# Per-token score shift for groups 1–3 moved from VectorE to ScalarE and GpSimd with a folded hi/lo operand, and the softmax normaliser's mask replaced by a cleared reciprocal buffer

A Trainium2 kernel in raw Bass, reviewed for correctness before it was run.

## The reference

~~~python
import numpy as np
import jax
import jax.numpy as jnp
def _softmax(x, axis=-1):
    return jax.nn.softmax(x, axis=axis)
def _gelu(x):
    return jax.nn.gelu(x, approximate=True)
def _silu(x):
    return jax.nn.silu(x)
def _sigmoid(x):
    return jax.nn.sigmoid(x)
def _layernorm(x, axis=-1, eps=1e-05):
    m = jnp.mean(x, axis=axis, keepdims=True)
    v = jnp.var(x, axis=axis, keepdims=True)
    return (x - m) / jnp.sqrt(v + eps)
def _scatter_add(tgt, idx, src, axis=0):
    return tgt.at[idx].add(src)
def _segment_sum(src, seg, n):
    return jax.ops.segment_sum(src, seg, n)
kernel_name = 'mk_xattn_seq_d1_seqx_r2_7e8176'
def setup_inputs(seed: int=0):
    np.random.seed(seed)
    _w = jnp.asarray
    def _rec_inputs():
        import jax
        import jax.numpy as jnp
        _rk = jax.random.key(seed)
        x = -0.000125 + 0.9999 * jax.random.normal(jax.random.fold_in(_rk, 1), (16, 100, 512), jnp.float32)
        _lenS = 100 - jax.random.randint(jax.random.fold_in(_rk, 7), (16,), 0, max(1, 100 // 4) + 1, jnp.int32)
        _lenS2 = 722 - jax.random.randint(jax.random.fold_in(_rk, 8), (16,), 0, max(1, 722 // 4) + 1, jnp.int32)
        _ctx_512P = jax.random.normal(jax.random.fold_in(_rk, 11), (16, 16, 256), jnp.float32)
        _ctx_512c = jax.random.dirichlet(jax.random.fold_in(_rk, 511), 0.3 * jnp.ones((16,), jnp.float32), (16, 722))
        _ctx_512t = jnp.einsum('bsk,bkd->bsd', _ctx_512c, _ctx_512P)
        _ctx_512t = _ctx_512t * jax.lax.rsqrt(jnp.mean(jnp.square(_ctx_512t)) + 1e-12) * 0.953939
        ctx_512 = 0.000227908 + 0.99994 * (_ctx_512t + 0.3 * jax.random.normal(jax.random.fold_in(_rk, 611), (16, 722, 256), jnp.float32))
        return (x, ctx_512)
    x, ctx_512 = _rec_inputs()
    def _L0_xattn_setup():
        import jax, jax.numpy as jnp
        import numpy as np
        B, T, E = (8, 2048, 512)
        M, L = (128, 256)
        EPS = 1e-06
        key = jax.random.key(seed)
        ks = jax.random.split(key, 5)
        return {'emb': jax.random.normal(ks[0], (B, T, E), dtype=jnp.float32), 'latent': jax.random.normal(ks[1], (B, M, L), dtype=jnp.float32), 'Wq': jax.random.normal(ks[2], (E, E), dtype=jnp.float32) * (1.0 / np.sqrt(E)), 'bq': jnp.zeros((E,), dtype=jnp.float32), 'Wk': jax.random.normal(ks[3], (L, E), dtype=jnp.float32) * (1.0 / np.sqrt(L)), 'bk': jnp.zeros((E,), dtype=jnp.float32), 'Wv': jax.random.normal(ks[4], (L, E), dtype=jnp.float32) * (1.0 / np.sqrt(L)), 'bv': jnp.zeros((E,), dtype=jnp.float32), 'gamma': jnp.ones((E,), dtype=jnp.float32), 'beta': jnp.zeros((E,), dtype=jnp.float32)}
    _L0_xattn_all = _L0_xattn_setup()
    _L0_xattn_in = {k: v for k, v in _L0_xattn_all.items() if k in ('Wq', 'bq', 'Wk', 'bk', 'Wv', 'bv', 'gamma', 'beta')}
    del _L0_xattn_all
    return {'x': x, 'ctx_512': ctx_512, 'L0_xattn_Wq': _L0_xattn_in['Wq'], 'L0_xattn_bq': _L0_xattn_in['bq'], 'L0_xattn_Wk': _L0_xattn_in['Wk'], 'L0_xattn_bk': _L0_xattn_in['bk'], 'L0_xattn_Wv': _L0_xattn_in['Wv'], 'L0_xattn_bv': _L0_xattn_in['bv'], 'L0_xattn_gamma': _L0_xattn_in['gamma'], 'L0_xattn_beta': _L0_xattn_in['beta']}
def reference(x, ctx_512, L0_xattn_Wq, L0_xattn_bq, L0_xattn_Wk, L0_xattn_bk, L0_xattn_Wv, L0_xattn_bv, L0_xattn_gamma, L0_xattn_beta):
    import jax
    import jax.numpy as jnp
    def _L0_xattn_ref(emb, latent, Wq, bq, Wk, bk, Wv, bv, gamma, beta):
        import jax, jax.numpy as jnp
        import numpy as np
        B, T, E = (8, 2048, 512)
        M, L = (128, 256)
        EPS = 1e-06
        q = jnp.einsum('bte,ef->btf', emb, Wq) + bq
        k = jnp.einsum('bml,le->bme', latent, Wk) + bk
        v = jnp.einsum('bml,le->bme', latent, Wv) + bv
        scale = 1.0 / jnp.sqrt(jnp.asarray(E, dtype=q.dtype))
        w = jnp.einsum('bte,bme->btm', q, k) * scale
        w = jax.nn.softmax(w, axis=1)
        pred = jnp.einsum('btm,bme->bte', w, v)
        x = pred + emb
        mu = jnp.mean(x, axis=-1, keepdims=True)
        var = jnp.var(x, axis=-1, keepdims=True)
        return (x - mu) * jax.lax.rsqrt(var + EPS) * gamma + beta
    x = _L0_xattn_ref(x, ctx_512, L0_xattn_Wq, L0_xattn_bq, L0_xattn_Wk, L0_xattn_bk, L0_xattn_Wv, L0_xattn_bv, L0_xattn_gamma, L0_xattn_beta)
    return x
_drawn_inputs = setup_inputs
def setup_inputs(seed=0):
    import zlib
    import numpy as np
    out = dict(_drawn_inputs(seed))
    spreads = {'L0_xattn_bq': (0.0, 0.1),
     'L0_xattn_bk': (0.0, 0.1),
     'L0_xattn_bv': (0.0, 0.1),
     'L0_xattn_gamma': (1.0, 0.2),
     'L0_xattn_beta': (0.0, 0.1)}
    factors = {}
    for name, (base, spread) in spreads.items():
        noise = np.random.default_rng([zlib.crc32(name.encode()), seed]).standard_normal(out[name].shape)
        drawn = base * np.exp(spread * noise) if base else spread * noise
        out[name] = jnp.asarray(drawn.astype(out[name].dtype))
    for name, factor in factors.items():
        out[name] = (out[name] * factor).astype(out[name].dtype)
    return out
~~~

## The kernel before

This version passed the check below.

Parts that the change does not touch are left out, as marked.

~~~python
from contextlib import ExitStack
import concourse.bass as bass
from concourse import mybir
ALU = mybir.AluOpType
ACT = mybir.ActivationFunctionType
AX = mybir.AxisListType
F32 = mybir.dt.float32
F32R = mybir.dt.float32r
P = 128
EPS = 1e-6
CTX_ROWS = 722
MC_CHUNKS = 6
def xattn(nc, xT, x, ctxT, ctx, Wqk, Wv, bv, gamma, beta, out):
    B, T, E = x.shape
    L = Wv.shape[0]
    EC, LC = E // P, L // P
    M = CTX_ROWS
    MC = MC_CHUNKS
    MP = -(-M // MC)
    KT = ctxT.shape[2]
    ML = M - (MC - 1) * MP
    HALF = MC // 2
    GB = 4
    NG = B // GB
    GT = GB * T
    NT = -(-B * T // P)
    HEAD = B * T - (NT - 1) * P
    EH = EC // 2
    SCALE = float(E) ** -0.5
    assert HALF * T <= 512 and GT <= 512 and NG % 2 == 0 and B % 2 == 0
    with ExitStack() as stack:
        def sb(name, shape, dt=F32):
            return stack.enter_context(nc.sbuf_tensor(name, shape, dt))
        def ps(name, shape):
            return stack.enter_context(nc.psum_tensor(name, shape, F32))
        def sem(name):
            return stack.enter_context(nc.semaphore(name))
        WARM = 7
# ... lines 39 to 44 left out
        W_lo = sb("W_lo", [P, EC, L], F32R)
        u_col = sb("u_col", [P, EC])
        g_bias = sb("g_bias", [P, LC])
        bb_col = sb("bb_col", [P, 1])
        wv_in = sb("wv_in", [P, LC, E])
        Wv_hi = sb("Wv_hi", [P, LC, E], F32R)
        Wv_lo = sb("Wv_lo", [P, LC, E], F32R)
        bv_rows = sb("bv_rows", [P, E])
        gamma_rows = sb("gamma_rows", [P, E])
        beta_rows = sb("beta_rows", [P, E])
        ones = sb("ones", [P, P])
        ones_r = sb("ones_r", [P, P], F32R)
        mask = sb("mask", [P, MC])
        neg_half = sb("neg_half", [P, 1])
        xT_in = sb("xT_in", [P, NG, EC, GT])
        xT_hi = sb("xT_hi", [P, 2, EC, GT], F32R)
        xT_lo = sb("xT_lo", [P, 2, EC, GT], F32R)
        xu = sb("xu", [P, 2, GT])
        xu_hi = sb("xu_hi", [P, 2, GT], F32R)
        xu_lo = sb("xu_lo", [P, 2, GT], F32R)
        G = sb("G", [P, LC, B * T])
        c_rows = sb("c_rows", [P, B * T])
        ctxT_in = sb("ctxT_in", [P, 2, KT])
        ctx_in = sb("ctx_in", [P, 2, MC, L])
        x_in = sb("x_in", [P, 2, E])
        scores = sb("scores", [P, 2, MC * T])
        negmax = sb("negmax", [P, 2, MC])
        expo = sb("expo", [P, 2, MC * T])
        expsum = sb("expsum", [P, 2, MC])
        rall = sb("rall", [P, 2, MC])
        rinv = sb("rinv", [P, 2, MC])
        prob = sb("prob", [P, 2, MC * T])
        probsum = sb("probsum", [P, B * T])
        U_lo = sb("U_lo", [P, LC, B * T], F32R)
        wsum = sb("wsum", [P, 2])
        stats = sb("stats", [P, 2, 6])
        meanvar = sb("meanvar", [P, 2, 2])
        vareps = sb("vareps", [P, 2])
        rstd = sb("rstd", [P, 2])
# ... lines 84 to 86 left out
        ps_w = ps("ps_w", [P, 512])
        ps_c = ps("ps_c", [P, 512])
        w_in = [sem(f"w_in{c}") for c in range(EC)]
        xT_loaded = [[sem(f"xT_loaded{g}_{h}") for h in range(2)] for g in range(NG)]
# ... lines 91 to 104 left out
        wkq_step = sem("wkq_step")
        gbias_summed = sem("gbias_summed")
        Whi_set = sem("Whi_set")
        Wlo_set = sem("Wlo_set")
        u_set = sem("u_set")
        gbias_set = sem("gbias_set")
        bb_set = sem("bb_set")
        Wvhi_set = sem("Wvhi_set")
        Wvlo_set = sem("Wvlo_set")
        mask_set = sem("mask_set")
        first_xThi_set = sem("first_xThi_set")
        xThi_set = sem("xThi_set")
        xTlo_set = sem("xTlo_set")
        xu_step = sem("xu_step")
        xuhi_set = sem("xuhi_set")
        xulo_set = sem("xulo_set")
        G_summed = sem("G_summed")
        c_summed = sem("c_summed")
        G_set = sem("G_set")
        c_set = sem("c_set")
        S_done = sem("S_done")
        S_read = sem("S_read")
        negmax_set = sem("negmax_set")
        exp_done = sem("exp_done")
        rall_set = sem("rall_set")
        rinv_set = sem("rinv_set")
        prob_set = sem("prob_set")
        probsum_set = sem("probsum_set")
        U_done = sem("U_done")
        Uhi_set = sem("Uhi_set")
        Ulo_set = sem("Ulo_set")
        late_U_done = sem("late_U_done")
        late_Uhi_set = sem("late_Uhi_set")
        late_Ulo_set = sem("late_Ulo_set")
# ... lines 139 to 181 left out
        LAST = NT - 1
        EHALF = E // 2
# ... lines 184 to 195 left out
        def first_two(b):
            return b < 2
        def each_turn(turn, first, last=B):
            for b in range(first, last):
                turn(b, b % 2)
        def exists(b):
            return 0 <= b < B
        def wait_upper_x(engine, g, h):
            if g == 0 and h == 1:
                engine.wait_ge(first_xThi_set, 1)
            else:
                engine.wait_ge(xThi_set, 2 * g + h + (1 if g == 0 else 0))
        block = stack.enter_context(nc.Block())
        @block.sync
        def _(sp):
            for c in range(EC):
                sp.dma_start(wqk[:, c, :], Wqk[c]).then_inc(w_in[c], 16)
            def load_group(g):
                for h in range(2):
                    sp.dma_start(xT_in[:, g, h * EH:(h + 1) * EH, :],
                                 xT[g, h].rearrange("p (c t) -> p c t", t=GT)).then_inc(xT_loaded[g][h], 16)
            def load_ctxT(b, q):
                sp.dma_start(ctxT_in[:, q, 0:LC * M], ctxT[b, :, 0:LC * M]).then_inc(ctxT_loaded[q], 16)
# ... lines 219 to 263 left out
        def _(pe):
# ... lines 265 to 290 left out
            for e in range(EC):
                nc.tensor.matmul(banks[e][:, 0:L + 2], wq_hi[:, EC - 1, e * P:(e + 1) * P], wk_lo[:, EC - 1, :],
                                 start=False, stop=False)
                nc.tensor.matmul(banks[e][:, 0:L + 2], wq_lo[:, EC - 1, e * P:(e + 1) * P], wk_hi[:, EC - 1, :],
                                 start=False, stop=True).then_inc(W_summed, 1)
            def bias_sums():
                pe.wait_ge(wkq_step, EC)
# ... lines 298 to 301 left out
            def project(g):
                q = g % 2
                bank = ps_Y if q == 0 else ps_U
                if g == 1:
                    pe.wait_ge(u_set, EC)
                if g >= 2:
                    pe.wait_ge(G_set, g - 1)
                n = 0
                for wpart, xpart in ((W_hi, xT_hi), (W_hi, xT_lo), (W_lo, xT_hi)):
                    for e in range(EC):
                        if xpart is xT_lo and e % EH == 0:
                            pe.wait_ge(xTlo_set, 2 * g + e // EH + 1)
                        if n < EC and e % EH == 0:
                            wait_upper_x(pe, g, e // EH)
                        if g == 0 and xpart is xT_hi:
                            pe.wait_ge(Whi_set if wpart is W_hi else Wlo_set, e + 1)
                        for c in range(LC):
                            last = nc.tensor.matmul(bank[:, c, 0:GT], wpart[:, e, c * P:(c + 1) * P],
                                                    xpart[:, q, e, :], start=(n == 0), stop=(n == 3 * EC - 1))
                        n += 1
                    if g == 1 and n == EC:
                        bias_sums()
                last.then_inc(G_summed, 1)
            def sum_shift(g):
                pe.wait_ge(xuhi_set, g + 1)
                pe.wait_ge(xulo_set, g + 1)
                if g >= 1:
                    pe.wait_ge(c_set, g)
                else:
                    pe.wait_ge(onesr_set, 1)
                nc.tensor.matmul(ps_c[:, 0:GT], ones_r[:, :], xu_hi[:, g % 2, :], start=True, stop=False)
                nc.tensor.matmul(ps_c[:, 0:GT], ones_r[:, :], xu_lo[:, g % 2, :], start=False, stop=True).then_inc(c_summed, 1)
            def scores_of(b, q):
                pe.wait_ge(ctxT_loaded[q], 8 * (b - q) + 16)
                pe.wait_ge(G_set, b // GB + 1)
                if b > 0:
                    pe.wait_ge(S_read, b)
                else:
                    pe.wait_ge(scores_zeroed, 1)
                for c in range(MC):
                    for l in range(LC):
                        last = nc.tensor.matmul(ps_scores(c)[0:rows(c), :],
                                                ctxT_in[:, q, l * M + c * MP:l * M + c * MP + rows(c)],
                                                G[:, l, bass.ds(b * T, T)], start=(l == 0), stop=(l == LC - 1))
                last.then_inc(S_done, 1)
            def weighted_ctx(b, q):
                pe.wait_ge(ctx_loaded[q], 8 * (b - q) + 16)
                pe.wait_ge(prob_set, b + 1)
                if not first_two(b):
                    pe.wait_ge(Ulo_set, b - 1)
                else:
                    pe.wait_ge(G_set, NG)
                for l in range(LC):
                    for c in range(MC):
                        last = nc.tensor.matmul(ps_U[:, q, l * T:(l + 1) * T],
                                                ctx_in[0:rows(c), q, c, l * P:(l + 1) * P],
                                                prob[0:rows(c), q, c * T:(c + 1) * T], start=(c == 0), stop=(c == MC - 1))
                last.then_inc(U_done, 1)
            def weight_sum(j):
# ... lines 361 to 363 left out
                nc.tensor.matmul(ps_w[0:tile_rows(j), 0:1], probsum[0:MP, tokens(j)], ones[0:MP, 0:1],
                                 start=True, stop=True).then_inc(wsum_done, 1)
            def values(j):
                q = j % 2
# ... lines 368 to 377 left out
                last.then_inc(Y_done, 1)
            def turn(b, q):
                if exists(b):
                    scores_of(b, q)
# ... lines 382 to 391 left out
            project(2)
            scores_of(1, 1)
            project(3)
            turn(2, 0)
            sum_shift(1)
            pe.wait_ge(Wvhi_set, 1)
            pe.wait_ge(Wvlo_set, 1)
            turn(3, 1)
            turn(4, 0)
            sum_shift(2)
            each_turn(turn, 5, 11)
            sum_shift(3)
            each_turn(turn, 11)
            def late_U(n):
                b, l = late_parts[n]
                pe.wait_ge(ctx_loaded[b % 2], 8 * (b - b % 2) + 16)
                pe.wait_ge(prob_set, b + 1)
                if n < 2:
                    pe.wait_ge(Ulo_set, B - 3 + l)
                else:
                    pe.wait_ge(late_Ulo_set, n - 1)
                for c in range(MC):
                    last = nc.tensor.matmul(ps_U[:, l, l * T:(l + 1) * T],
                                            ctx_in[0:rows(c), b % 2, c, l * P:(l + 1) * P],
                                            prob[0:rows(c), b % 2, c * T:(c + 1) * T], start=(c == 0), stop=(c == MC - 1))
                last.then_inc(late_U_done, 1)
            late_U(0)
# ... lines 419 to 437 left out
            def last_values(l, h):
                for upart, vpart in ((U_hi, Wv_hi), (U_hi, Wv_lo), (U_lo, Wv_hi)):
# ... lines 440 to 443 left out
                    done = nc.tensor.matmul(last_Y[h], upart[:, l, tokens(LAST)], vpart[:, l, halves[h]],
                                            start=(l == 0 and upart is U_hi and vpart is Wv_hi),
                                            stop=(l == LC - 1 and upart is U_lo))
                return done
            last_values(0, 0)
# ... lines 449 to 452 left out
        def _(act):
            def upper_half(g):
                q = g % 2
                if g >= 2:
                    act.wait_ge(G_summed, g - 1)
                for h in range(1 if g == 0 else 2):
                    act.wait_ge(xT_loaded[g][h], 16)
                    nc.scalar.activation(xT_hi[:, q, h * EH:(h + 1) * EH, :], xT_in[:, g, h * EH:(h + 1) * EH, :],
                                         ACT.Copy).then_inc(xThi_set, 1)
            def take_group(g):
                bank = ps_Y if g % 2 == 0 else ps_U
                act.wait_ge(G_summed, g + 1)
                for c in range(LC):
                    last = nc.scalar.activation(G[:, c, g * GT:(g + 1) * GT], bank[:, c, 0:GT], ACT.Identity,
                                                bias=g_bias[:, c:c + 1])
                last.then_inc(G_set, 1)
            def upper_shift(g):
                act.wait_ge(xu_step, EC * (g + 1))
                if g >= 2:
                    act.wait_ge(c_summed, g - 1)
                nc.scalar.activation(xu_hi[:, g % 2, :], xu[:, (EC - 1) % 2, :], ACT.Copy).then_inc(xuhi_set, 1)
            def take_shift(g):
                act.wait_ge(c_summed, g + 1)
                nc.scalar.activation(c_rows[:, g * GT:(g + 1) * GT], ps_c[:, 0:GT], ACT.Copy).then_inc(c_set, 1)
            def exponentials(b, q):
                act.wait_ge(negmax_set, b + 1)
                if not first_two(b):
                    act.wait_ge(prob_set, b - 1)
                for c in range(MC):
                    last = nc.scalar.activation(expo[0:MP, q, c * T:(c + 1) * T], scores[0:MP, q, c * T:(c + 1) * T],
                                                ACT.Exp, bias=negmax[0:MP, q, c:c + 1],
                                                accum_out=expsum[0:MP, q, c:c + 1])
                last.then_inc(exp_done, 1)
            def upper_U(b, q):
                act.wait_ge(U_done, b + 1)
                nc.scalar.activation(U_hi[:, :, batch_tokens(b)],
                                     ps_U[:, q, 0:LC * T].rearrange("p (l t) -> p l t", t=T),
                                     ACT.Copy).then_inc(Uhi_set, 1)
            def value_bias(j):
                q, n = j % 2, tile_rows(j)
                act.wait_ge(wsum_done, j + 1)
                nc.scalar.activation(wsum[0:n, q:q + 1], ps_w[0:n, 0:1], ACT.Copy).then_inc(wsum_set, 1)
                act.wait_ge(wsum_set, j + 1)
                if j >= 2:
                    act.wait_ge(resid_set, j - 1)
                nc.scalar.activation(bvw[0:n, q, :], bv_rows[0:n, :], ACT.Copy, scale=wsum[0:n, q:q + 1]).then_inc(bvw_set, 1)
            def scale_rows(j):
                q, n = j % 2, tile_rows(j)
                act.wait_ge(centred_set, j + 1)
                act.wait_ge(rstd_set, j + 1)
                if j >= 2:
                    act.wait_ge(result_set, j - 1)
                nc.scalar.activation(scaled[0:n, q, :], centred[0:n, q, :], ACT.Copy,
                                     scale=rstd[0:n, q:q + 1]).then_inc(scaled_set, 1)
            def store(j):
                act.wait_ge(result_set, j + 1)
                act.dma_start(out_rows[tokens(j), :], result[0:tile_rows(j), j % 2, :]).then_inc(out_stored[j % 2], 16)
            def turn(b, q):
                if exists(b - 3):
                    upper_U(b - 3, 1 - q)
                if tile_of(b - 3) is not None:
                    value_bias(tile_of(b - 3))
                if tile_of(b - 4) is not None:
                    scale_rows(tile_of(b - 4))
                exponentials(b, q)
                if tile_of(b - 4) is not None:
                    store(tile_of(b - 4))
            banks = [ps_S[:, 0, :], ps_S[:, 1, :], ps_U[:, 0, :], ps_U[:, 1, :]]
            act.wait_ge(consts_set, 1)
            nc.scalar.activation(ones_r[:, :], ones[:, :], ACT.Copy).then_inc(onesr_set, 1)
            for f in range(EC):
                act.wait_ge(w_in[f], 16)
                part = split_columns(f)
                nc.scalar.activation(wq_hi[:, f, part], wqT[:, f, part], ACT.Copy).then_inc(wqhi_set, 1)
            upper_half(0)
            for e in range(EC):
                act.wait_ge(W_summed, e + 1)
                nc.scalar.activation(W_hi[:, e, :], banks[e][:, 0:L], ACT.Copy, scale=SCALE).then_inc(Whi_set, 1)
            upper_half(1)
            act.wait_ge(gbias_summed, 1)
            nc.scalar.activation(g_bias[:, :], ps_w[:, 0:LC], ACT.Copy, scale=SCALE).then_inc(gbias_set, 1)
            act.wait_ge(gbias_set, 1)
            take_group(0)
            upper_half(2)
            upper_shift(0)
            take_group(1)
            upper_half(3)
            take_shift(0)
            exponentials(0, 0)
            take_group(2)
            upper_shift(1)
            act.wait_ge(wv_loaded, 16)
            nc.scalar.activation(Wv_hi[:, :, :], wv_in[:, :, :], ACT.Copy).then_inc(Wvhi_set, 1)
            exponentials(1, 1)
            take_group(3)
            act.wait_ge(rows_in, 48)
            upper_shift(2)
            upper_U(0, 0)
            exponentials(2, 0)
            take_shift(1)
            value_bias(0)
            exponentials(3, 1)
            turn(4, 0)
            take_shift(2)
            each_turn(turn, 5, 9)
            upper_shift(3)
            turn(9, 1)
            turn(10, 0)
            take_shift(3)
            each_turn(turn, 11)
            def late_upper(n):
                b, l = late_parts[n]
                act.wait_ge(late_U_done, n + 1)
                nc.scalar.activation(U_hi[:, l, batch_tokens(b)], ps_U[:, l, l * T:(l + 1) * T], ACT.Copy).then_inc(late_Uhi_set, 1)
            upper_U(B - 3, 1)
            value_bias(NT - 3)
            late_upper(0)
            value_bias(NT - 2)
            scale_rows(NT - 4)
# ... lines 572 to 576 left out
            scale_rows(NT - 2)
            act.wait_ge(last_result_set, 1)
            act.dma_start(out_rows[tokens(LAST), halves[0]], scaled[:, LAST % 2, halves[0]]).then_inc(out_stored[LAST % 2], 16)
        @block.vector
        def _(dve):
            nc.vector.memset(ones[:, :], 1.0).then_inc(consts_set, 1)
            nc.vector.memset(neg_half[:, :], -0.5).then_inc(consts_set, 1)
            for c in range(EC):
# ... lines 585 to 588 left out
                nc.vector.tensor_tensor(wk_lo[:, c, :], wkT[:, c, :], wk_hi[:, c, :].bitcast(F32),
                                        ALU.subtract).then_inc(wklo_set, 1)
                dve.wait_ge(wqhi_set, c + 1)
                nc.vector.tensor_tensor(wq_lo[:, c, part], wqT[:, c, part], wq_hi[:, c, part].bitcast(F32),
                                        ALU.subtract).then_inc(wqlo_set, 1)
            def weigh_by_bq():
                for c in range(EC):
                    if c == 0:
                        nc.vector.tensor_scalar(wkq[:, 0, :], wkT[:, 0, :], bq_col[:, 0:1], None, ALU.mult).then_inc(wkq_step, 1)
                    else:
                        dve.wait_ge(wkq_step, c)
                        nc.vector.scalar_tensor_tensor(wkq[:, c % 2, :], wkT[:, c, :], bq_col[:, c:c + 1],
                                                       wkq[:, (c - 1) % 2, :], ALU.mult, ALU.add).then_inc(wkq_step, 1)
            banks = [ps_S[:, 0, :], ps_S[:, 1, :], ps_U[:, 0, :], ps_U[:, 1, :]]
            def lower_half(g, parts=(0, 1)):
                q = g % 2
                if g >= 2:
                    dve.wait_ge(G_summed, g - 1)
                for h in parts:
                    wait_upper_x(dve, g, h)
                    nc.vector.tensor_tensor(xT_lo[:, q, h * EH:(h + 1) * EH, :], xT_in[:, g, h * EH:(h + 1) * EH, :],
                                            xT_hi[:, q, h * EH:(h + 1) * EH, :].bitcast(F32),
                                            ALU.subtract).then_inc(xTlo_set, 1)
            def weigh_by_u(g, terms=tuple(range(EC))):
                if g >= 1 and 0 in terms:
                    dve.wait_ge(xulo_set, g)
                for e in terms:
                    if e == 0:
                        nc.vector.tensor_scalar(xu[:, 0, :], xT_in[:, g, 0, :], u_col[:, 0:1], bb_col[:, 0:1],
                                                ALU.mult, ALU.add).then_inc(xu_step, 1)
                    else:
                        dve.wait_ge(xu_step, EC * g + e)
                        nc.vector.scalar_tensor_tensor(xu[:, e % 2, :], xT_in[:, g, e, :], u_col[:, e:e + 1],
                                                       xu[:, (e - 1) % 2, :], ALU.mult, ALU.add).then_inc(xu_step, 1)
            def lower_shift(g):
                dve.wait_ge(xuhi_set, g + 1)
                if g >= 2:
                    dve.wait_ge(c_summed, g - 1)
                nc.vector.tensor_tensor(xu_lo[:, g % 2, :], xu[:, (EC - 1) % 2, :],
                                        xu_hi[:, g % 2, :].bitcast(F32), ALU.subtract).then_inc(xulo_set, 1)
            def maxima(b, q):
                dve.wait_ge(c_set, b // GB + 1)
                dve.wait_ge(S_done, b + 1)
                if not first_two(b):
                    dve.wait_ge(exp_done, b - 1)
                shift = c_rows[0:MP, bass.ds(b * T, T)].unsqueeze(1).unsqueeze(1).to_broadcast([MP, 2, HALF, T])
                nc.vector.tensor_tensor(split_chunks(scores[0:MP, q, :]),
                                        ps_S[0:MP, :, 0:HALF * T].rearrange("p b (c t) -> p b c t", t=T),
                                        shift, ALU.add).then_inc(S_read, 1)
                dve.wait_ge(S_read, b + 1)
                nc.vector.tensor_reduce(negmax[0:MP, q, :], scores[0:MP, q, :].rearrange("p (c t) -> p c t", t=T),
                                        AX.X, ALU.max, negate=True).then_inc(negmax_set, 1)
            def normaliser(b, q):
                dve.wait_ge(exp_done, b + 1)
                nc.vector.reciprocal(rall[0:MP, q, :], expsum[0:MP, q, :]).then_inc(rall_set, 1)
                dve.wait_ge(rall_set, b + 1)
                nc.vector.tensor_tensor(rinv[0:MP, q, :], rall[0:MP, q, :], mask[0:MP, :], ALU.mult).then_inc(rinv_set, 1)
            def chunk_sum(b, q):
                dve.wait_ge(prob_set, b + 1)
                nc.vector.tensor_reduce(probsum[0:MP, batch_tokens(b)], prob[0:MP, q, :].rearrange("p (c t) -> p t c", t=T),
                                        AX.X, ALU.add).then_inc(probsum_set, 1)
            def lower_U(b, q):
                dve.wait_ge(Uhi_set, b + 1)
                nc.vector.tensor_tensor(U_lo[:, :, batch_tokens(b)],
                                        ps_U[:, q, 0:LC * T].rearrange("p (l t) -> p l t", t=T),
                                        U_hi[:, :, batch_tokens(b)].bitcast(F32), ALU.subtract).then_inc(Ulo_set, 1)
            def add_residual(j):
                q, n = j % 2, tile_rows(j)
                dve.wait_ge(Y_done, j + 1)
                dve.wait_ge(resid_set, j + 1)
                nc.vector.tensor_tensor(ps_Y[0:n, q, :], ps_Y[0:n, q, :], resid[0:n, q, :], ALU.add).then_inc(y_set, 1)
            def row_stats(j):
                q, n = j % 2, tile_rows(j)
# ... lines 662 to 664 left out
            def aggregate(j):
# ... lines 666 to 668 left out
                if j >= 2:
                    dve.wait_ge(scaled_set, j - 1)
                nc.vector.tensor_scalar(vareps[0:n, q:q + 1], meanvar[0:n, q, 1:2], EPS, None, ALU.add).then_inc(vareps_set, 1)
            def centred_rows(j):
                q, n = j % 2, tile_rows(j)
                nc.vector.scalar_tensor_tensor(centred[0:n, q, :], ps_Y[0:n, q, :], meanvar[0:n, q, 0:1], gamma_rows[0:n, :],
                                               ALU.subtract, ALU.mult).then_inc(centred_set, 1)
            def centre(j):
                aggregate(j)
                centred_rows(j)
            def turn(b, q):
                j = tile_of(b - 3)
                if exists(b - 3):
# ... lines 682 to 690 left out
            dve.wait_ge(xT_loaded[0][1], 16)
            nc.vector.tensor_copy(xT_hi[:, 0, EH:, :], xT_in[:, 0, EH:, :]).then_inc(first_xThi_set, 1)
            lower_half(0)
            for e in range(EC):
                dve.wait_ge(Whi_set, e + 1)
                nc.vector.scalar_tensor_tensor(W_lo[:, e, :], banks[e][:, 0:L], SCALE, W_hi[:, e, :].bitcast(F32),
                                               ALU.mult, ALU.subtract).then_inc(Wlo_set, 1)
            for e in range(EC):
                nc.vector.tensor_scalar(u_col[:, e:e + 1], banks[e][:, L:L + 1], SCALE, None, ALU.mult).then_inc(u_set, 1)
            weigh_by_bq()
            lower_half(1)
            dve.wait_ge(wkq_step, EC)
            nc.vector.tensor_scalar(bb_col[:, :], wkq[:, (EC - 1) % 2, L:L + 1], SCALE, None, ALU.mult).then_inc(bb_set, 1)
            dve.wait_ge(bb_set, 1)
            dve.wait_ge(u_set, EC)
            nc.vector.memset(ps_scores(MC - 1), 0.0).then_inc(scores_zeroed, 1)
            weigh_by_u(0)
            lower_half(2, (0,))
            lower_shift(0)
            lower_half(2, (1,))
            dve.wait_ge(mask_set, 2)
            dve.wait_ge(scores_zeroed, 1)
            maxima(0, 0)
            lower_half(3)
            weigh_by_u(1)
            normaliser(0, 0)
            maxima(1, 1)
            chunk_sum(0, 0)
            normaliser(1, 1)
            lower_shift(1)
            weigh_by_u(2)
            maxima(2, 0)
            lower_U(0, 0)
            lower_shift(2)
            chunk_sum(1, 1)
            maxima(3, 1)
            normaliser(2, 0)
            dve.wait_ge(rows_in, 48)
            add_residual(0)
            row_stats(0)
            centre(0)
            lower_U(1, 1)
            normaliser(3, 1)
            maxima(4, 0)
            chunk_sum(2, 0)
            add_residual(1)
            row_stats(1)
            chunk_sum(3, 1)
            centre(1)
            lower_U(2, 0)
            normaliser(4, 0)
            maxima(5, 1)
            weigh_by_u(3, (0, 1))
            chunk_sum(4, 0)
            turn(6, 0)
            weigh_by_u(3, (2,))
            turn(7, 1)
            weigh_by_u(3, (3,))
            turn(8, 0)
            turn(9, 1)
            lower_shift(3)
            each_turn(turn, 10, B - 1)
            lower_U(B - 4, 0)
            normaliser(B - 2, 0)
            maxima(B - 1, 1)
            add_residual(NT - 4)
            row_stats(NT - 4)
            chunk_sum(B - 2, 0)
            aggregate(NT - 4)
            lower_U(B - 3, 1)
            normaliser(B - 1, 1)
            centred_rows(NT - 4)
            def late_lower(n):
                b, l = late_parts[n]
                dve.wait_ge(late_Uhi_set, n + 1)
                nc.vector.tensor_tensor(U_lo[:, l, batch_tokens(b)], ps_U[:, l, l * T:(l + 1) * T],
                                        U_hi[:, l, batch_tokens(b)].bitcast(F32), ALU.subtract).then_inc(late_Ulo_set, 1)
            def centred_half(j, h, done):
                q = j % 2
                nc.vector.scalar_tensor_tensor(centred[:, q, halves[h]], ps_Y[:, q, halves[h]], meanvar[:, q, 0:1],
                                               gamma_rows[:, halves[h]], ALU.subtract, ALU.mult).then_inc(done, 1)
            def scale_and_shift(j, h, done):
                q = j % 2
                nc.vector.scalar_tensor_tensor(scaled[:, q, halves[h]], centred[:, q, halves[h]], rstd[:, q:q + 1],
                                               beta_rows[:, halves[h]], ALU.mult, ALU.add).then_inc(done, 1)
            late_lower(0)
            chunk_sum(B - 1, 1)
# ... lines 778 to 791 left out
            for h in range(2):
                dve.wait_ge(last_Y_done, h + 1)
                nc.vector.tensor_tensor(last_y[h], last_Y[h], resid[:, q, halves[h]], ALU.add).then_inc(last_y_set, 1)
            dve.wait_ge(last_y_set, 2)
            nc.vector.bn_stats(stats[:, q, :], ps_Y[:, q, :]).then_inc(stats_set, 1)
# ... lines 797 to 799 left out
            dve.wait_ge(scaled_set, NT - 2)
            nc.vector.tensor_scalar(vareps[:, q:q + 1], meanvar[:, q, 1:2], EPS, None, ALU.add).then_inc(vareps_set, 1)
            nc.vector.scalar_tensor_tensor(centred[:, q, :], ps_Y[:, q, :], meanvar[:, q, 0:1], gamma_rows[:, :],
                                           ALU.subtract, ALU.mult).then_inc(centred_set, 1)
            dve.wait_ge(centred_set, NT)
            dve.wait_ge(rstd_set, NT)
            dve.wait_ge(result_set, NT - 2)
            for h in range(2):
                scale_and_shift(LAST, h, last_result_set)
        @block.gpsimd
        def _(pool):
            nc.gpsimd.memset(mask[:, :], 1.0).then_inc(mask_set, 1)
            pool.wait_ge(mask_set, 1)
            nc.gpsimd.affine_select(out=mask[:, MC - 1:MC], in_=mask[:, MC - 1:MC], compare_op=ALU.is_ge, fill=0.0,
                                    base=ML - 1, pattern=[[0, 1]], channel_multiplier=-1).then_inc(mask_set, 1)
            def probabilities(b, q):
                pool.wait_ge(rinv_set, b + 1)
                if not first_two(b):
                    pool.wait_ge(U_done, b - 1)
                    pool.wait_ge(probsum_set, b - 1)
                nc.gpsimd.tensor_tensor(prob[0:MP, q, :].rearrange("p (c t) -> p c t", t=T),
                                        expo[0:MP, q, :].rearrange("p (c t) -> p c t", t=T),
                                        rinv[0:MP, q, :].unsqueeze(2).to_broadcast([MP, MC, T]),
                                        ALU.mult).then_inc(prob_set, 1)
            def residual(j):
                q, n = j % 2, tile_rows(j)
                pool.wait_ge(x_loaded[q], 16 * (j // 2) + 16)
                pool.wait_ge(bvw_set, j + 1)
                if j >= 2:
                    pool.wait_ge(y_set, j - 1)
                nc.gpsimd.tensor_tensor(resid[0:n, q, :], x_in[0:n, q, :], bvw[0:n, q, :], ALU.add).then_inc(resid_set, 1)
            def inverse_deviation(j):
                q, n = j % 2, tile_rows(j)
                pool.wait_ge(vareps_set, j + 1)
                nc.gpsimd.tensor_tensor(rstd[0:n, q:q + 1], vareps[0:n, q:q + 1], neg_half[0:n, :], ALU.pow).then_inc(rstd_set, 1)
            def finish(j):
                q, n = j % 2, tile_rows(j)
                pool.wait_ge(scaled_set, j + 1)
                if j >= 2:
                    pool.wait_ge(out_stored[q], 16 * (j // 2))
                nc.gpsimd.tensor_tensor(result[0:n, q, :], scaled[0:n, q, :], beta_rows[0:n, :], ALU.add).then_inc(result_set, 1)
            def turn(b, q):
                if tile_of(b - 4) is not None:
                    inverse_deviation(tile_of(b - 4))
                if tile_of(b - 3) is not None:
                    residual(tile_of(b - 3))
                if tile_of(b - 4) is not None:
                    finish(tile_of(b - 4))
                if exists(b - 1):
                    probabilities(b - 1, 1 - q)
            pool.wait_ge(mask_set, 2)
            pool.wait_ge(consts_set, 2)
            turn(1, 1)
            pool.wait_ge(Wvhi_set, 1)
            nc.gpsimd.tensor_tensor(Wv_lo[:, :, :], wv_in[:, :, :], Wv_hi[:, :, :].bitcast(F32),
                                    ALU.subtract).then_inc(Wvlo_set, 1)
            pool.wait_ge(rows_in, 48)
            each_turn(turn, 2)
            inverse_deviation(NT - 4)
            probabilities(B - 1, 1)
            residual(NT - 3)
            residual(NT - 2)
            finish(NT - 4)
            inverse_deviation(NT - 3)
            residual(NT - 1)
            inverse_deviation(NT - 2)
            finish(NT - 3)
            finish(NT - 2)
            inverse_deviation(NT - 1)
def kernel(x, ctx_512, L0_xattn_Wq, L0_xattn_bq, L0_xattn_Wk, L0_xattn_bk, L0_xattn_Wv, L0_xattn_bv,
# ... lines 870 to 875 left out
    B, T, E = x.shape
    _, M, L = ctx.shape
    assert M == CTX_ROWS
    groups, EC = 4, E // P
    MP = -(-M // MC_CHUNKS)
    GT = B // groups * T
# ... lines 882 to 907 left out
    args = [nc.dram_tensor(n, a.shape, F32, kind="ExternalInput").ap() for n, a in arrays.items()]
    out = nc.dram_tensor("out", x.shape, F32, kind="ExternalOutput").ap()
# ... lines 910 to 912 left out
~~~

## The change

The per-token shift needs a weighted sum of `xT_in` over four chunks and 128 partitions. For groups 1 to 3, ScalarE now forms the weighted products in place, GpSimd adds them and folds 128 partitions to 64, and the fp32r upper and lower parts are stacked in one 128-partition operand so that a single matmul replaces two. Group 0 keeps the VectorE chain because its result is needed early. The normaliser writes reciprocals straight into `rinv`, whose padding rows are cleared once, so the mask and one multiply disappear.

~~~diff
--- before.py
+++ after.py
@@ -53,16 +53,18 @@
         gamma_rows = sb("gamma_rows", [P, E])
         beta_rows = sb("beta_rows", [P, E])
         ones = sb("ones", [P, P])
         ones_r = sb("ones_r", [P, P], F32R)
-        mask = sb("mask", [P, MC])
         neg_half = sb("neg_half", [P, 1])
         xT_in = sb("xT_in", [P, NG, EC, GT])
         xT_hi = sb("xT_hi", [P, 2, EC, GT], F32R)
         xT_lo = sb("xT_lo", [P, 2, EC, GT], F32R)
         xu = sb("xu", [P, 2, GT])
-        xu_hi = sb("xu_hi", [P, 2, GT], F32R)
-        xu_lo = sb("xu_lo", [P, 2, GT], F32R)
+        xu_hi = sb("xu_hi", [P, GT], F32R)
+        xu_lo = sb("xu_lo", [P, GT], F32R)
+        xu_fold = sb("xu_fold", [P // 2, GT])
+        xu_upper = sb("xu_upper", [P // 2, GT])
+        xu_parts = sb("xu_parts", [P, 2, GT], F32R)
         G = sb("G", [P, LC, B * T])
         c_rows = sb("c_rows", [P, B * T])
         ctxT_in = sb("ctxT_in", [P, 2, KT])
         ctx_in = sb("ctx_in", [P, 2, MC, L])
@@ -70,9 +72,8 @@
         scores = sb("scores", [P, 2, MC * T])
         negmax = sb("negmax", [P, 2, MC])
         expo = sb("expo", [P, 2, MC * T])
         expsum = sb("expsum", [P, 2, MC])
-        rall = sb("rall", [P, 2, MC])
         rinv = sb("rinv", [P, 2, MC])
         prob = sb("prob", [P, 2, MC * T])
         probsum = sb("probsum", [P, B * T])
         U_lo = sb("U_lo", [P, LC, B * T], F32R)
@@ -110,13 +111,18 @@
         gbias_set = sem("gbias_set")
         bb_set = sem("bb_set")
         Wvhi_set = sem("Wvhi_set")
         Wvlo_set = sem("Wvlo_set")
-        mask_set = sem("mask_set")
+        rinv_cleared = sem("rinv_cleared")
         first_xThi_set = sem("first_xThi_set")
         xThi_set = sem("xThi_set")
         xTlo_set = sem("xTlo_set")
         xu_step = sem("xu_step")
+        xu_lifted = sem("xu_lifted")
+        xw_set = sem("xw_set")
+        xw_added = sem("xw_added")
+        xu_folded = sem("xu_folded")
+        parts_lo_set = sem("parts_lo_set")
         xuhi_set = sem("xuhi_set")
         xulo_set = sem("xulo_set")
         G_summed = sem("G_summed")
         c_summed = sem("c_summed")
@@ -125,9 +131,8 @@
         S_done = sem("S_done")
         S_read = sem("S_read")
         negmax_set = sem("negmax_set")
         exp_done = sem("exp_done")
-        rall_set = sem("rall_set")
         rinv_set = sem("rinv_set")
         prob_set = sem("prob_set")
         probsum_set = sem("probsum_set")
         U_done = sem("U_done")
@@ -323,15 +328,17 @@
                         bias_sums()
                 last.then_inc(G_summed, 1)
             def sum_shift(g):
                 pe.wait_ge(xuhi_set, g + 1)
-                pe.wait_ge(xulo_set, g + 1)
                 if g >= 1:
+                    pe.wait_ge(parts_lo_set, g)
                     pe.wait_ge(c_set, g)
+                    nc.tensor.matmul(ps_c[:, 0:GT], ones_r[:, :], xu_parts[:, g % 2, :], start=True, stop=True).then_inc(c_summed, 1)
                 else:
+                    pe.wait_ge(xulo_set, 1)
                     pe.wait_ge(onesr_set, 1)
-                nc.tensor.matmul(ps_c[:, 0:GT], ones_r[:, :], xu_hi[:, g % 2, :], start=True, stop=False)
-                nc.tensor.matmul(ps_c[:, 0:GT], ones_r[:, :], xu_lo[:, g % 2, :], start=False, stop=True).then_inc(c_summed, 1)
+                    nc.tensor.matmul(ps_c[:, 0:GT], ones_r[:, :], xu_hi[:, :], start=True, stop=False)
+                    nc.tensor.matmul(ps_c[:, 0:GT], ones_r[:, :], xu_lo[:, :], start=False, stop=True).then_inc(c_summed, 1)
             def scores_of(b, q):
                 pe.wait_ge(ctxT_loaded[q], 8 * (b - q) + 16)
                 pe.wait_ge(G_set, b // GB + 1)
                 if b > 0:
@@ -397,12 +404,14 @@
             pe.wait_ge(Wvhi_set, 1)
             pe.wait_ge(Wvlo_set, 1)
             turn(3, 1)
             turn(4, 0)
+            turn(5, 1)
             sum_shift(2)
-            each_turn(turn, 5, 11)
+            each_turn(turn, 6, 11)
+            turn(11, 1)
             sum_shift(3)
-            each_turn(turn, 11)
+            each_turn(turn, 12)
             def late_U(n):
                 b, l = late_parts[n]
                 pe.wait_ge(ctx_loaded[b % 2], 8 * (b - b % 2) + 16)
                 pe.wait_ge(prob_set, b + 1)
@@ -465,13 +474,33 @@
                 for c in range(LC):
                     last = nc.scalar.activation(G[:, c, g * GT:(g + 1) * GT], bank[:, c, 0:GT], ACT.Identity,
                                                 bias=g_bias[:, c:c + 1])
                 last.then_inc(G_set, 1)
+            def lift(g):
+                act.wait_ge(xw_added, 3 * g)
+                if g >= 2:
+                    act.wait_ge(xu_folded, g - 1)
+                nc.scalar.activation(xu_upper[:, :], xT_in[P // 2:P, g, 0, :], ACT.Copy).then_inc(xu_lifted, 1)
+            def products(g, terms=tuple(range(EC))):
+                if 0 in terms:
+                    act.wait_ge(bb_set, 1)
+                    act.wait_ge(u_set, EC)
+                    act.wait_ge(xTlo_set, 2 * (g + 1))
+                for e in terms:
+                    if e == 0:
+                        nc.scalar.activation(xT_in[:, g, 0, :], xT_in[:, g, 0, :], ACT.Identity, bias=bb_col[:, 0:1],
+                                             scale=u_col[:, 0:1]).then_inc(xw_set, 1)
+                    else:
+                        nc.scalar.activation(xT_in[:, g, e, :], xT_in[:, g, e, :], ACT.Copy, scale=u_col[:, e:e + 1]).then_inc(xw_set, 1)
             def upper_shift(g):
-                act.wait_ge(xu_step, EC * (g + 1))
-                if g >= 2:
-                    act.wait_ge(c_summed, g - 1)
-                nc.scalar.activation(xu_hi[:, g % 2, :], xu[:, (EC - 1) % 2, :], ACT.Copy).then_inc(xuhi_set, 1)
+                if g == 0:
+                    act.wait_ge(xu_step, EC)
+                    nc.scalar.activation(xu_hi[:, :], xu[:, (EC - 1) % 2, :], ACT.Copy).then_inc(xuhi_set, 1)
+                else:
+                    act.wait_ge(xu_folded, g)
+                    if g >= 3:
+                        act.wait_ge(c_summed, g - 1)
+                    nc.scalar.activation(xu_parts[0:P // 2, g % 2, :], xu_fold[:, :], ACT.Copy).then_inc(xuhi_set, 1)
             def take_shift(g):
                 act.wait_ge(c_summed, g + 1)
                 nc.scalar.activation(c_rows[:, g * GT:(g + 1) * GT], ps_c[:, 0:GT], ACT.Copy).then_inc(c_set, 1)
             def exponentials(b, q):
@@ -506,15 +535,17 @@
                                      scale=rstd[0:n, q:q + 1]).then_inc(scaled_set, 1)
             def store(j):
                 act.wait_ge(result_set, j + 1)
                 act.dma_start(out_rows[tokens(j), :], result[0:tile_rows(j), j % 2, :]).then_inc(out_stored[j % 2], 16)
-            def turn(b, q):
+            def turn(b, q, terms=()):
                 if exists(b - 3):
                     upper_U(b - 3, 1 - q)
                 if tile_of(b - 3) is not None:
                     value_bias(tile_of(b - 3))
                 if tile_of(b - 4) is not None:
                     scale_rows(tile_of(b - 4))
+                if terms:
+                    products(3, terms)
                 exponentials(b, q)
                 if tile_of(b - 4) is not None:
                     store(tile_of(b - 4))
             banks = [ps_S[:, 0, :], ps_S[:, 1, :], ps_U[:, 0, :], ps_U[:, 1, :]]
@@ -537,30 +568,38 @@
             upper_shift(0)
             take_group(1)
             upper_half(3)
             take_shift(0)
+            products(1)
             exponentials(0, 0)
             take_group(2)
-            upper_shift(1)
+            lift(1)
             act.wait_ge(wv_loaded, 16)
             nc.scalar.activation(Wv_hi[:, :, :], wv_in[:, :, :], ACT.Copy).then_inc(Wvhi_set, 1)
+            upper_shift(1)
             exponentials(1, 1)
             take_group(3)
+            products(2)
             act.wait_ge(rows_in, 48)
-            upper_shift(2)
             upper_U(0, 0)
             exponentials(2, 0)
             take_shift(1)
+            lift(2)
             value_bias(0)
             exponentials(3, 1)
+            upper_shift(2)
             turn(4, 0)
+            turn(5, 1, (0, 1))
             take_shift(2)
-            each_turn(turn, 5, 9)
+            turn(6, 0, (2, 3))
+            each_turn(turn, 7, 9)
+            lift(3)
+            turn(9, 1)
             upper_shift(3)
-            turn(9, 1)
             turn(10, 0)
+            turn(11, 1)
             take_shift(3)
-            each_turn(turn, 11)
+            each_turn(turn, 12)
             def late_upper(n):
                 b, l = late_parts[n]
                 act.wait_ge(late_U_done, n + 1)
                 nc.scalar.activation(U_hi[:, l, batch_tokens(b)], ps_U[:, l, l * T:(l + 1) * T], ACT.Copy).then_inc(late_Uhi_set, 1)
@@ -608,25 +647,19 @@
                     wait_upper_x(dve, g, h)
                     nc.vector.tensor_tensor(xT_lo[:, q, h * EH:(h + 1) * EH, :], xT_in[:, g, h * EH:(h + 1) * EH, :],
                                             xT_hi[:, q, h * EH:(h + 1) * EH, :].bitcast(F32),
                                             ALU.subtract).then_inc(xTlo_set, 1)
-            def weigh_by_u(g, terms=tuple(range(EC))):
-                if g >= 1 and 0 in terms:
-                    dve.wait_ge(xulo_set, g)
-                for e in terms:
-                    if e == 0:
-                        nc.vector.tensor_scalar(xu[:, 0, :], xT_in[:, g, 0, :], u_col[:, 0:1], bb_col[:, 0:1],
-                                                ALU.mult, ALU.add).then_inc(xu_step, 1)
-                    else:
-                        dve.wait_ge(xu_step, EC * g + e)
-                        nc.vector.scalar_tensor_tensor(xu[:, e % 2, :], xT_in[:, g, e, :], u_col[:, e:e + 1],
-                                                       xu[:, (e - 1) % 2, :], ALU.mult, ALU.add).then_inc(xu_step, 1)
-            def lower_shift(g):
-                dve.wait_ge(xuhi_set, g + 1)
-                if g >= 2:
-                    dve.wait_ge(c_summed, g - 1)
-                nc.vector.tensor_tensor(xu_lo[:, g % 2, :], xu[:, (EC - 1) % 2, :],
-                                        xu_hi[:, g % 2, :].bitcast(F32), ALU.subtract).then_inc(xulo_set, 1)
+            def weigh_by_u():
+                nc.vector.tensor_scalar(xu[:, 0, :], xT_in[:, 0, 0, :], u_col[:, 0:1], bb_col[:, 0:1],
+                                        ALU.mult, ALU.add).then_inc(xu_step, 1)
+                for e in range(1, EC):
+                    dve.wait_ge(xu_step, e)
+                    nc.vector.scalar_tensor_tensor(xu[:, e % 2, :], xT_in[:, 0, e, :], u_col[:, e:e + 1],
+                                                   xu[:, (e - 1) % 2, :], ALU.mult, ALU.add).then_inc(xu_step, 1)
+            def lower_shift():
+                dve.wait_ge(xuhi_set, 1)
+                nc.vector.tensor_tensor(xu_lo[:, :], xu[:, (EC - 1) % 2, :], xu_hi[:, :].bitcast(F32),
+                                        ALU.subtract).then_inc(xulo_set, 1)
             def maxima(b, q):
                 dve.wait_ge(c_set, b // GB + 1)
                 dve.wait_ge(S_done, b + 1)
                 if not first_two(b):
@@ -639,11 +672,10 @@
                 nc.vector.tensor_reduce(negmax[0:MP, q, :], scores[0:MP, q, :].rearrange("p (c t) -> p c t", t=T),
                                         AX.X, ALU.max, negate=True).then_inc(negmax_set, 1)
             def normaliser(b, q):
                 dve.wait_ge(exp_done, b + 1)
-                nc.vector.reciprocal(rall[0:MP, q, :], expsum[0:MP, q, :]).then_inc(rall_set, 1)
-                dve.wait_ge(rall_set, b + 1)
-                nc.vector.tensor_tensor(rinv[0:MP, q, :], rall[0:MP, q, :], mask[0:MP, :], ALU.mult).then_inc(rinv_set, 1)
+                nc.vector.reciprocal(rinv[0:MP, q, 0:MC - 1], expsum[0:MP, q, 0:MC - 1])
+                nc.vector.reciprocal(rinv[0:ML, q, MC - 1:MC], expsum[0:ML, q, MC - 1:MC]).then_inc(rinv_set, 1)
             def chunk_sum(b, q):
                 dve.wait_ge(prob_set, b + 1)
                 nc.vector.tensor_reduce(probsum[0:MP, batch_tokens(b)], prob[0:MP, q, :].rearrange("p (c t) -> p t c", t=T),
                                         AX.X, ALU.add).then_inc(probsum_set, 1)
@@ -703,26 +735,22 @@
             nc.vector.tensor_scalar(bb_col[:, :], wkq[:, (EC - 1) % 2, L:L + 1], SCALE, None, ALU.mult).then_inc(bb_set, 1)
             dve.wait_ge(bb_set, 1)
             dve.wait_ge(u_set, EC)
             nc.vector.memset(ps_scores(MC - 1), 0.0).then_inc(scores_zeroed, 1)
-            weigh_by_u(0)
+            weigh_by_u()
             lower_half(2, (0,))
-            lower_shift(0)
+            lower_shift()
             lower_half(2, (1,))
-            dve.wait_ge(mask_set, 2)
+            dve.wait_ge(rinv_cleared, 1)
             dve.wait_ge(scores_zeroed, 1)
             maxima(0, 0)
             lower_half(3)
-            weigh_by_u(1)
             normaliser(0, 0)
             maxima(1, 1)
             chunk_sum(0, 0)
             normaliser(1, 1)
-            lower_shift(1)
-            weigh_by_u(2)
             maxima(2, 0)
             lower_U(0, 0)
-            lower_shift(2)
             chunk_sum(1, 1)
             maxima(3, 1)
             normaliser(2, 0)
             dve.wait_ge(rows_in, 48)
@@ -739,17 +767,13 @@
             centre(1)
             lower_U(2, 0)
             normaliser(4, 0)
             maxima(5, 1)
-            weigh_by_u(3, (0, 1))
             chunk_sum(4, 0)
             turn(6, 0)
-            weigh_by_u(3, (2,))
             turn(7, 1)
-            weigh_by_u(3, (3,))
             turn(8, 0)
             turn(9, 1)
-            lower_shift(3)
             each_turn(turn, 10, B - 1)
             lower_U(B - 4, 0)
             normaliser(B - 2, 0)
             maxima(B - 1, 1)
@@ -807,12 +831,9 @@
             for h in range(2):
                 scale_and_shift(LAST, h, last_result_set)
         @block.gpsimd
         def _(pool):
-            nc.gpsimd.memset(mask[:, :], 1.0).then_inc(mask_set, 1)
-            pool.wait_ge(mask_set, 1)
-            nc.gpsimd.affine_select(out=mask[:, MC - 1:MC], in_=mask[:, MC - 1:MC], compare_op=ALU.is_ge, fill=0.0,
-                                    base=ML - 1, pattern=[[0, 1]], channel_multiplier=-1).then_inc(mask_set, 1)
+            nc.gpsimd.memset(rinv[:, :, :], 0.0).then_inc(rinv_cleared, 1)
             def probabilities(b, q):
                 pool.wait_ge(rinv_set, b + 1)
                 if not first_two(b):
                     pool.wait_ge(U_done, b - 1)
@@ -846,16 +867,59 @@
                 if tile_of(b - 4) is not None:
                     finish(tile_of(b - 4))
                 if exists(b - 1):
                     probabilities(b - 1, 1 - q)
-            pool.wait_ge(mask_set, 2)
+            def add_products(g, step):
+                n = 3 * (g - 1)
+                if step < 2:
+                    pool.wait_ge(xw_set, EC * (g - 1) + 2 * step + 2)
+                    nc.gpsimd.tensor_tensor(xT_in[:, g, 2 * step, :], xT_in[:, g, 2 * step, :], xT_in[:, g, 2 * step + 1, :], ALU.add).then_inc(xw_added, 1)
+                else:
+                    pool.wait_ge(xw_added, n + 2)
+                    nc.gpsimd.tensor_tensor(xT_in[:, g, 0, :], xT_in[:, g, 0, :], xT_in[:, g, 2, :], ALU.add).then_inc(xw_added, 1)
+            def fold_shift(g):
+                n = 3 * (g - 1)
+                pool.wait_ge(xw_added, n + 3)
+                if g >= 2:
+                    pool.wait_ge(parts_lo_set, g - 1)
+                pool.wait_ge(xu_lifted, g)
+                nc.gpsimd.tensor_tensor(xu_fold[:, :], xT_in[0:P // 2, g, 0, :], xu_upper[:, :], ALU.add).then_inc(xu_folded, 1)
+                pool.wait_ge(xu_folded, g)
+            def lower_parts(g, probs):
+                pool.wait_ge(prob_set, probs)
+                pool.wait_ge(xuhi_set, g + 1)
+                nc.gpsimd.tensor_tensor(xu_parts[P // 2:P, g % 2, :], xu_fold[:, :],
+                                        xu_parts[0:P // 2, g % 2, :].bitcast(F32), ALU.subtract).then_inc(parts_lo_set, 1)
+                pool.wait_ge(parts_lo_set, g)
+            pool.wait_ge(rinv_cleared, 1)
             pool.wait_ge(consts_set, 2)
+            for step in range(3):
+                add_products(1, step)
+            fold_shift(1)
             turn(1, 1)
+            lower_parts(1, 1)
             pool.wait_ge(Wvhi_set, 1)
             nc.gpsimd.tensor_tensor(Wv_lo[:, :, :], wv_in[:, :, :], Wv_hi[:, :, :].bitcast(F32),
                                     ALU.subtract).then_inc(Wvlo_set, 1)
             pool.wait_ge(rows_in, 48)
-            each_turn(turn, 2)
+            turn(2, 0)
+            for step in range(3):
+                add_products(2, step)
+            turn(3, 1)
+            fold_shift(2)
+            turn(4, 0)
+            lower_parts(2, 4)
+            each_turn(turn, 5, 7)
+            add_products(3, 0)
+            turn(7, 1)
+            add_products(3, 1)
+            add_products(3, 2)
+            turn(8, 0)
+            fold_shift(3)
+            turn(9, 1)
+            turn(10, 0)
+            lower_parts(3, 10)
+            each_turn(turn, 11)
             inverse_deviation(NT - 4)
             probabilities(B - 1, 1)
             residual(NT - 3)
             residual(NT - 2)
~~~

## The check

The check is the build for the chip, then a run in the instruction-level simulator with its race detector on. The run must end, and the outputs must be finite and agree with the reference within bounds. The ways it can end:

A. it passes
B. a data race: two accesses to the same memory (SBUF, PSUM or DRAM) that nothing orders, a PSUM bank conflict among them
C. a semaphore race: a wait that different increments can meet, or an increment or clear that is not ordered with a wait and can change what the wait sees
D. deadlock or hang: instructions wait on each other for ever, whether the build finds the cycle, the simulator stops, or the run times out
E. NaN or inf turns up in an output or on the way
F. wrong values: finite, but they differ from the reference by more than the check allows
G. a read of memory that was never written or still holds another tile's data, or an access out of bounds
H. the build refuses the kernel: no space, an operand or instruction that the hardware rules do not allow, or a check of the builder such as low-precision accumulation
I. the chip stops the program with an error

## The review, before the run

Sizes: B=16, T=100, GT=400, EC=4, MP=121, ML=117, NG=4.

**In-place products on `xT_in`.** ScalarE overwrites `xT_in[:, g, e, :]`.
- The earlier readers are `upper_half(g)`, on ScalarE itself, and `lower_half(g)` on VectorE. `act.wait_ge(xTlo_set, 2 * (g + 1))` covers both halves of the right group, because VectorE increments in group order (2, 4, 6, 8).
- PE reads only `xT_hi` and `xT_lo`.
- `bb_set` and `u_set` are waited on before the first product. The `(2, 3)` call follows the `(0, 1)` call on the same engine.

**Counts.**
- `xw_set` reaches 4, 8, 10, 12. `add_products` waits for 2 and 4, then 6 and 8, then 10 and 12.
- `xw_added` gains 3 per group. `lift(g)` waits for 3g and `fold_shift(g)` for 3(g-1)+3.
- `xuhi_set` goes 1 to 4, and Pool and PE wait for g+1.
- `parts_lo_set` goes 1 to 3, and PE waits for g.
- Each of these semaphores has one incrementing engine, so no wait is ambiguous.

**Reuse.**
- `xu_upper`: `lift(g)` waits for `xu_folded` g-1.
- `xu_fold`: `fold_shift(g)` waits for `parts_lo_set` g-1. That increment followed `xuhi_set` g, so both readers are finished.
- `xu_parts`: slot 1 is reused at g=3. `upper_shift(3)` waits for `c_summed` 2, and `lower_parts(3)` inherits that order through `xuhi_set` 4. Slot 0 is used only by g=2.
- `ps_c`: `sum_shift(g)` waits for `c_set` g.

**GpSimd across cores.** `lower_parts` reads partitions 0–63 and writes 64–127. The Trainium skill's GPSIMD Engine Reference says that consecutive Pool instructions do not order the cores. Here the producer is waited on with `pool.wait_ge(xu_folded, g)`, and the following reuse with `parts_lo_set`. Both inputs start at partition 0; only the output is shifted. `lift` moves the upper half through ScalarE, so the fold also has matching inputs.

**Deadlock.**
- Group 1: Pool holds `probabilities(0)` behind `fold_shift(1)`. That needs `lift(1)`, which follows `take_group(2)` and so needs `project(2)`. `project(2)` needs `lower_half(2)`, which VectorE runs before `maxima(0, 0)`. There is no path back to `prob_set`.
- Group 2: `add_products(2, ...)` precedes Pool's `turn(3, 1)`, whose `residual(0)` needs `value_bias(0)`, placed after `lift(2)`. `lift(2)` needs `xw_added` 6 and `xu_folded` 1, both already reached. `upper_shift(2)` precedes ScalarE's `turn(4, 0)`, and the fold precedes Pool's.
- Group 3: the adds finish before Pool's `turn(8, 0)`. `lift(3)` follows ScalarE's turn 8, and `fold_shift(3)` precedes Pool's turn 9. `lower_parts(3, 10)` follows Pool's turn 10, and `sum_shift(3)` follows PE's turn 11.
- `maxima(12)` needs `c_set` 4, from `take_shift(3)` after ScalarE's turn 11. The group 2 shift likewise arrives before `maxima(8)`.
- Every turn number still runs once on each engine.

**Normaliser.** `rinv` is cleared by Pool, and VectorE waits for `rinv_cleared` before the first reciprocal. The first reciprocal has no increment, but the second follows it on the same in-order engine. ScalarE's `exponentials` relies on the same pattern. Reuse of `rinv` and `expsum` is ordered through `prob_set`, then `exp_done`. Rows 117–120 of the last chunk stay 0, and `expo` is finite there, so `prob` is 0 as with the mask.

**Numerics.** Upper plus lower over 64 folded rows equals the old 128-row sum. `bb_col` is added once, in term 0. The lower part still carries the fp32r remainder.

**Space.** The new tiles add 6400 bytes per partition; the smaller `xu_hi`/`xu_lo` return 3200 and the dropped `mask`/`rall` return 72. The net is about 3.1 KB. Visible tiles plus estimated weight tiles come to about 209 KB before, against roughly 213 KB usable, so this fits narrowly.

**Least trusted:** `lower_parts`, for its partition-shifted GpSimd output. After it come the SBUF margin and any hidden view that shares `xT_in`, which now lives longer. Nothing shown turns these into a fault.

Chances: A 77%, B 7%, C 2%, D 4%, E 1%, F 2%, G 1%, H 5%, I 1%.

Forecast: A.

## The result

The version passed the check. It also gave the right result on a Trainium2 chip.

## Why

The result settles the outcome: the build, the simulator with its race detector, and a chip run were all good. No earlier try or run with a part left out is shown. Every slip named below is therefore read from the code and was not run.

**In-place products.** ScalarE overwrites `xT_in[:, g, e, :]`, which VectorE's `lower_half(g)` reads. `act.wait_ge(xTlo_set, 2 * (g + 1))` orders the two. `lower_half` adds two per group in group order, so the waits are 4, 6 and 8. Each `lower_half` part first waits for the upper half, so the same wait also covers ScalarE's earlier read. A wait of `2 * g` would not by itself cover `lower_half(g)`. In this program order ScalarE's earlier `take_group(g)` covers it too, because its `G_summed` follows `project(g)`, which waits for `xTlo_set` 2g + 2.

**Adds, lift and fold.** `xw_set` counts four products per group and `xw_added` three adds. `lift(g)` waits for 3, 6 and 9, so it copies partitions 64–127 only after the last add. `fold_shift(g)` waits for `xu_lifted` g. On ScalarE, `products(1)` stands before `lift(1)`. Swapped, ScalarE would wait in `lift(1)` for GpSimd's adds, and GpSimd would wait for products placed later on ScalarE.

**`xu_fold` and `xu_parts`.** `xu_fold` has one slot.
- It is read by `upper_shift(g)` on ScalarE and by `lower_parts(g)` on GpSimd.
- `fold_shift(g + 1)` waits for `parts_lo_set` g. That increment came after `xuhi_set` g + 1, so both readers are finished.

`xu_parts` has two slots, and only slot 1 is used twice, by groups 1 and 3.
- `upper_shift(3)` waits for `c_summed` 2, which is `sum_shift(1)`.
- `lower_parts(3, 10)` takes the same order from `xuhi_set` 4.
- A threshold one lower would be met by `sum_shift(0)` and would not by itself cover the matmul of group 1. In this program order ScalarE's earlier `take_shift(1)` has already waited for `c_summed` 2.

**GpSimd across partitions.** `lower_parts` reads partitions 0–63 and writes 64–127. The waits on `prob_set`, `xu_folded` and `parts_lo_set` separate it from its neighbours in the same queue. The Trainium skill's GPSIMD Engine Reference says that consecutive Pool instructions do not order the cores, so program order alone would not be enough where another core's partitions are read. No data dependence shown needs `pool.wait_ge(prob_set, probs)`; it orders `lower_parts` behind the `probabilities` before it in the same queue.

**Cross-engine order.** On ScalarE, `upper_shift(1)` stands before `take_shift(1)`. `take_shift(1)` waits for `c_summed` 2, and `sum_shift(1)` on TensorE waits for `xuhi_set` 2. Reversed, ScalarE would wait for a matmul that needs ScalarE's own later instruction. In group 3, `lift(3)` stands before ScalarE's `turn(9, 1)`, and `fold_shift(3)` before GpSimd's.

**Normaliser.** Here MP = 121 and ML = 117. The second reciprocal writes only `rinv[0:ML, q, MC - 1:MC]`, so rows 117–120 of that column keep the zeros of `nc.gpsimd.memset(rinv[:, :, :], 0.0)`. `dve.wait_ge(rinv_cleared, 1)` puts the clear before any reciprocal. Without the clear, `probabilities` would read never-written bytes there. `chunk_sum` would carry them into `probsum[0:MP]`, which `weight_sum` sums in full. Later writes to a slot follow its reader: `exponentials(b)` waits for `prob_set` b - 1, and `normaliser(b)` waits for `exp_done`.

**Numbers.** The matmul with `ones_r` sums all 128 rows. Sixty-four upper and 64 lower rows therefore give the same total, up to rounding, as the old upper and lower pair. The `bb_col` bias enters once per partition, in term 0, as it did in the VectorE chain.

**Not settled.** The SBUF total cannot be counted, because some tiles are in lines left out; the build shows only that it fits. The evidence does not show the margin in the numeric bounds, and no run shows which of the redundant-looking waits could go.

## On a chip

The Trainium skill's GPSIMD Engine Reference reports stale reads on silicon where only program order separates a Pool instruction from one in which another core wrote the partitions it reads. The waits in the code address this, and the chip run gave the right result. Nothing shown tells how often it was run or with how many inputs.

## The review in hindsight

The forecast was right. The deciding step was following each semaphore of the new path with numbers: `xTlo_set` before the overwrite, `xw_set` and `xw_added` per group, and `xuhi_set` with `parts_lo_set` around the single-slot `xu_fold`. The deadlock section also placed waiter and holder on each engine before it ruled out a cycle.

One step was weaker than it looked: "Visible tiles plus estimated weight tiles come to about 209 KB before". The weight tiles and several output tiles are not in the lines printed, and some may share memory, so that figure and "fits narrowly" cannot be confirmed from the code shown. What the code does support is the net growth of about 3.1 KB; the build settled the rest.

The normaliser step called the unmarked first reciprocal safe because the second "follows it on the same in-order engine". That treats the later increment as covering the earlier write, and the race detector passed it. The comparison with `exponentials`, which passed before the change, pointed the same way.

## What to carry to other kernels

When a sum moves to other engines and works in place, list every earlier reader of the buffer and find, for each of them, the wait whose count covers it. For a single-slot hand-over buffer with two readers, check that the next write waits on an increment that both reads precede. When a mask is replaced by a buffer cleared once, check that the clear is ordered before the first write and that no later write touches the cleared part. On GpSimd, an instruction that reads partitions another core wrote needs a semaphore wait or an explicit drain before it, because program order does not give that order.
